# A change to a kernel

A Trainium2 kernel in raw Bass. Each change is traced through the code before it is run; then its result is given, and at the end why.

## The inputs

The reference program's inputs, by name, type and shape:

~~~text
x: float32 [4, 512, 256]
ctx_1024: float32 [4, 512, 256]
L0_xattn_Wq: float32 [256, 256]
L0_xattn_bq: float32 [256]
L0_xattn_Wk: float32 [256, 256]
L0_xattn_bk: float32 [256]
L0_xattn_Wv: float32 [256, 256]
L0_xattn_bv: float32 [256]
L0_xattn_Wo: float32 [256, 256]
L0_xattn_bo: float32 [256]
L0_ffn_w1: float32 [1024, 256]
L0_ffn_b1: float32 [1024]
L0_ffn_w2: float32 [256, 1024]
L0_ffn_b2: float32 [256]
~~~

## The kernel

This version passes the check below. Parts that the changes do not touch are left out, as marked.

~~~python
from contextlib import ExitStack
import numpy as np
import concourse.bass as bass
import concourse.mybir as mybir
F32 = mybir.dt.float32
BF16 = mybir.dt.bfloat16
I16 = mybir.dt.int16
I32 = mybir.dt.int32
ALU = mybir.AluOpType
ACT = mybir.ActivationFunctionType
AX = mybir.AxisListType
P = 128
NB, L, D = 4, 512, 256
H, DK = 16, 16
FF = 1024
NA = L // P
NC = D // P
NK = FF // P
TOPK = 6
NG = 2
GR = NB // NG * H
RE_E, IM_E, RE_O, IM_O = range(4)
NPART = 6
EPS = 1e-5
ABSENT = -3.0e38
SLOT = {0: 0, 3: 1, 2: 2, 1: 3}
# ... lines 27 to 32 left out
    def cos(f, n):
        return np.cos(theta * (np.multiply.outer(f, n) % L))
    def sin(f, n):
        return np.sin(theta * (np.multiply.outer(f, n) % L))
# ... lines 37 to 44 left out
    def im_even(n):
        rows = -c_even * sin(even, n)
        rows[0] = np.cos(np.pi * n) / L
        return rows
# ... lines 49 to 57 left out
def build(nc, x, ctx, wq_t, wkv_t, wo_t, bq, bkv, bo, w1_t, b1, w2_t, b2, c_forward, c_corr, c_out, c_eye, c_parts, out):
    es = ExitStack()
    with es:
        def sb(name, shape, dt=F32):
            return es.enter_context(nc.sbuf_tensor(name, shape, dt))
        def sem(name):
            return es.enter_context(nc.semaphore(name))
# ... lines 65 to 172 left out
        psum = es.enter_context(nc.psum_tensor("psum", [P, 8, L], F32))
        def bank(i):
            return psum[:, i, :]
        K_BANKS, Q_BANKS, A_BANKS = 0, 4, 6
        I_BANKS, O_BANKS, X_BANKS = 6, 2, 4
        M_BANKS = (A_BANKS, 0)
        H_BANKS, Y_BANKS, T_BANKS = 0, 4, 6
        def tile(m, j, back):
            return m - (back - j + NA - 1) // NA, (j - back) % NA, m * NA + (j - back)
        def t_bank(i):
            return bank(T_BANKS + i).bitcast(BF16)
        def x_bank(i):
            return bank(X_BANKS + i).bitcast(BF16)
        def rows(g):
            return slice(g * GR, (g + 1) * GR)
        s = {}
        for name in ("c_fwd_in", "wq_in", "wkv_in", "bias_in", "late_in", "b1_in", "b1_step", "b1_made", "s_full_made", "s_hi_made", "s_part_made", "s_mid_made", "aug_made", "w1_in", "w2_in", "x_in0", "x_in1", "x_in2", "x_in3", "c_in0", "c_in1", "c_in2", "c_in3",
# ... lines 190 to 197 left out
                     "stats2_made", "mv2_made", "xc_made", "xmax_made", "xv_made", "xve_made", "xr_made", "xraw_made", "xm_made", "xinv_made", "xscale_made", "xround", "xq_made", "b2_added",
                     "xt_done", "xt_copied", "h_done", "hid_made", "hss_made", "hmax_made", "hms_made", "hr_made", "hr127_made", "hm_made", "hinv_made", "hdeq_made",
                     "hscale_made", "hround", "hq_made", "ht_done", "ht_copied", "y_done", "y_made",
                     "stored"):
            s[name] = sem(name)
# ... lines 203 to 205 left out
        def by_heads(ap):
            return ap.rearrange("p f (h d) -> p f h d", d=DK)
        block = es.enter_context(nc.Block())
        @block.sync
        def _(sp):
# ... lines 211 to 231 left out
            for n in (2, 3):
                sp.wait_ge(s["cs_made"], n - 1)
                sp.dma_start(ctx_in[:, n % 2], ctx_v[:, n]).then_inc(s[f"c_in{n}"], 16)
            with sp.Fori(0, NB) as m:
                for j in range(NA):
                    sp.wait_ge(s["y_made"], m * NA + (j + 1))
                    sp.dma_start(out_v[:, m, j], res[:, m, j]).then_inc(s["stored"], 16)
            sp.wait_ge(s["stored"], 16 * NA * NB)
        LATE = 5 * 16
        @block.tensor
        def _(pe):
            def spectrum(dst, even, odd, c, done):
                cols = slice(c * P, (c + 1) * P)
                parts = dst.rearrange("q (k f) -> q k f", k=4)
                pe.matmul(parts[:, 0:2, 0:64], even[:, 0, cols], forward[:, 0:128].rearrange("p (k f) -> p k f", k=2),
                          start=True, stop=False)
                pe.matmul(parts[:, 0:2, 64:128], even[:, 1, cols], forward[:, 128:256].rearrange("p (k f) -> p k f", k=2),
                          start=False, stop=False)
                pe.matmul(dst[:, 256:512], odd[:, 0, cols], forward[:, 256:512], start=False, stop=False)
                pe.matmul(dst[:, 256:512], odd[:, 1, cols], forward[:, 512:768], start=False, stop=True).then_inc(done, 1)
            pe.wait_ge(s["c_fwd_in"], 16)
            def transform(n, between=None):
# ... lines 254 to 273 left out
            def kv_spectra(n, fam):
                if fam == 0:
                    pe.wait_ge(s["wkv_in"], 16)
                    pe.wait_ge(s["spec_copied"], n * 4 + 2)
                for part in range(2):
                    ft = 2 * fam + part
                    if n:
                        pe.wait_ge(s["kv_copied"], n * 4 - 3 + ft)
                    for c in range(NC):
                        mm = pe.matmul(bank(K_BANKS + ft), c_f[:, c, ft * P:(ft + 1) * P], wkv[:, c, :],
                                       start=(c == 0), stop=(c == NC - 1))
                    mm.then_inc(s["kv_done"], 1)
            def q_spectra(n, fam):
                if fam == 0:
                    pe.wait_ge(s["wq_in"], 16)
                    pe.wait_ge(s["spec_copied"], n * 4 + 4)
                if n:
                    pe.wait_ge(s["prod_used"], n * 2 - 1 + fam)
                for part in range(2):
                    ft = 2 * fam + part
                    for c in range(NC):
                        mm = pe.matmul(psum[:, Q_BANKS + fam, part * D:(part + 1) * D], x_f[:, c, ft * P:(ft + 1) * P],
                                       wq[:, c, :], start=(c == 0), stop=(c == NC - 1))
                mm.then_inc(s["q_done"], 1)
            def correlate(g):
                pe.wait_ge(s["cross_made"], g * 4 + 4)
                pe.wait_ge(s["late_in"], LATE)
                if g:
                    pe.wait_ge(s["kv_copied"], 4 * NB)
                for ft in range(4):
                    mm = pe.matmul(psum[0:GR, M_BANKS[g], :], cross[:, ft, rows(g)], to_corr[:, ft, :], start=(ft == 0), stop=(ft == 3))
                mm.then_inc(s["corr_done"], 1)
            def turn_g(g):
                pe.wait_ge(s["g_made"], g + 1)
                for a in range(NA):
                    mm = pe.transpose(psum[:, M_BANKS[g] + 1, a * GR:(a + 1) * GR], chosen[:, a * P:(a + 1) * P], eye[0:GR, 0:GR])
                mm.then_inc(s["g_t_done"], 1)
            def spectrum_g(g):
                pe.wait_ge(s["gs_made"], g * 2 + 2)
                gf = psum[:, M_BANKS[g], 0:4 * GR].rearrange("p (k n) -> p k n", k=4)
                r = rows(g)
                for part in range(2):
                    pe.matmul(gf[0:64, part, :], forward[:, part * 64:(part + 1) * 64], g_even[:, 0, r], start=True, stop=True)
                    pe.matmul(gf[64:128, part, :], forward[:, 128 + part * 64:128 + (part + 1) * 64], g_even[:, 1, r], start=True, stop=True)
                for part in range(2):
                    pe.matmul(gf[:, 2 + part, :], forward[:, 256 + part * P:256 + (part + 1) * P], g_odd[:, 0, r], start=True, stop=False)
                    mm = pe.matmul(gf[:, 2 + part, :], forward[:, 512 + part * P:512 + (part + 1) * P], g_odd[:, 1, r], start=False, stop=True)
                mm.then_inc(s["g_f_done"], 1)
            transform(0)
            transform(1)
            transform(2, between=lambda: correlate(0))
            turn_g(0)
            transform(3, between=lambda: spectrum_g(0))
            def inverse(n, c):
                if c == 0:
                    pe.wait_ge(s["out_re_made"], n + 1)
                    pe.wait_ge(s["out_im_made"], n + 1)
                if n:
                    pe.wait_ge(s["at_used"], n * 4 + (c - 3))
                else:
                    pe.wait_ge(s["g_f_copied"], 2)
                for ft in range(4):
                    fam, part = divmod(ft, 2)
                    mm = pe.matmul(psum[:, I_BANKS + c, fam * D:(fam + 1) * D], out_f[:, fam, part, c * P:(c + 1) * P],
                                   to_out[:, ft, :], start=(ft == 0), stop=(ft == 3))
                mm.then_inc(s["at_done"], 1)
            def project(n, half):
                if half == 0:
                    pe.wait_ge(s["at_used"], n * 4 + 2)
                for k in range(2):
                    a = 2 * half + k
                    for c in range(NC):
                        mm = pe.matmul(psum[:, O_BANKS + half, k * D:(k + 1) * D], out_t[:, c, SLOT[a], :], wo[:, c, :],
                                       start=(c == 0), stop=(c == NC - 1))
                mm.then_inc(s["at_done"], 1)
            def turn_x(n):
                pe.wait_ge(s["aug_made"], n + 1)
                pe.wait_ge(s["xq_made"], n + 1)
                if n:
                    pe.wait_ge(s["xt_copied"], n * 2)
                t = x_bank(0).rearrange("p (a c r) -> p a c r", a=NA, c=NC)
                for a in range(NA):
                    for c in range(NC):
                        pe.transpose(t[:, a, c, :], xq[:, a, c * P:(c + 1) * P], eye16[:])
                for a in range(NA):
                    mm = pe.transpose(x_bank(1)[0:NPART, a * P:(a + 1) * P], aug[:, a, :], eye16[:])
                mm.then_inc(s["xt_done"], 1)
            inverse(0, 0)
            inverse(0, 1)
            correlate(1)
            project(0, 0)
            project(0, 1)
            inverse(1, 0)
            inverse(1, 1)
            turn_g(1)
            spectrum_g(1)
            project(1, 0)
            project(1, 1)
            pe.wait_ge(s["consts"], 3)
            for n in (2, 3):
                inverse(n, 0)
                inverse(n, 1)
                turn_x(n - 2)
                project(n, 0)
                project(n, 1)
            def up(m, j, first=False):
                _, _, t = tile(m, j, 0)
                if j == 0:
                    pe.wait_ge(s["xt_copied"], m * 2 + 2)
                if not first or j >= 2:
                    pe.wait_ge(s["hid_made"], t - 1)
                for half in range(2):
                    cols = slice(half * L, (half + 1) * L)
                    dst = bank(H_BANKS + 2 * (j % 2) + half)
                    for c in range(NC):
                        pe.matmul(dst, xq_t[:, m, j, c, :], w1q[:, c, cols], start=(c == 0), stop=False)
                    mm = pe.matmul(dst, aug_t[:, m, j, :], b1_rows[:, cols], start=False, stop=True)
                mm.then_inc(s["h_done"], 1)
            def turn_h(m, j, first=False):
                m, j, t = tile(m, j, 2)
                pe.wait_ge(s["hq_made"], t + 1)
                if not first or j >= 2:
                    pe.wait_ge(s["ht_copied"], t - 1)
                for k in range(NK):
                    mm = pe.transpose(t_bank(j % 2)[:, k * P:(k + 1) * P], hq[:, j % 2, k * P:(k + 1) * P], eye16[:])
                mm.then_inc(s["ht_done"], 1)
            def down(m, j):
                m, j, t = tile(m, j, 3)
                pe.wait_ge(s["ht_copied"], t + 1)
                for k in range(NK):
                    mm = pe.matmul(psum[:, Y_BANKS + j % 2, 0:D], hq_t[:, j % 2, k, :], w2q[:, k, :],
                                   start=(k == 0), stop=(k == NK - 1))
                mm.then_inc(s["y_done"], 1)
            pe.wait_ge(s["w_quantised"], 2)
            pe.wait_ge(s["b1_made"], 1)
            pe.wait_ge(s["at_used"], 4 * NB)
            up(0, 0, True)
            up(0, 1, True)
            turn_x(2)
            up(0, 2, True)
            turn_h(0, 2, True)
            up(0, 3, True)
            pe.wait_ge(s["xt_copied"], 2 * NB - 2)
            down(0, 3)
            turn_h(0, 3, True)
            pe.wait_ge(s["y_made"], 1)
            turn_x(3)
            with pe.Fori(1, NB) as m:
                for j in range(NA):
                    up(m, j)
                    if j == 0:
                        pe.wait_ge(s["xt_copied"], 2 * NB)
                    down(m, j)
                    turn_h(m, j)
            down(NB, 0)
            turn_h(NB, 0)
            down(NB, 1)
            turn_h(NB, 1)
            down(NB, 2)
        @block.scalar
        def _(act):
            def copy_spectra(n, k):
                for c in range(NC):
                    act.wait_ge(s["spec_done"], n * 4 + (2 * k + c + 1))
                    act.copy((c_f, x_f)[k][:, c, :], bank(A_BANKS + c)).then_inc(s["spec_copied"], 1)
            def copy_kv(n, ft):
                act.wait_ge(s["kv_done"], n * 4 + (ft + 1))
                act.copy(kv_f[:, n, ft, :], bank(K_BANKS + ft)).then_inc(s["kv_copied"], 1)
            def exponents(g):
                act.wait_ge(s["neg_made"], g + 1)
                act.wait_ge(s["corr_copied"], g + 1)
                act.activation(expd[:], corr[:, 0:L], ACT.Exp, bias=neg_top[:, 0:1]).then_inc(s["exp_made"], 1)
            def copy_g(g):
                act.wait_ge(s["g_t_done"], g + 1)
                act.copy(g_t[:, :, rows(g)], psum[:, M_BANKS[g] + 1, 0:NA * GR].rearrange("p (a n) -> p a n", a=NA)).then_inc(s["g_t_copied"], 1)
            act.wait_ge(s["consts"], 1)
            act.activation(warm[:], half_neg[:, 0:1], ACT.Exp)
            for n in range(NB):
                copy_spectra(n, 0)
                if n:
                    copy_spectra(n, 1)
                for ft in range(4):
                    copy_kv(n, ft)
                if n == 0:
                    copy_spectra(n, 1)
                if n == 2:
                    exponents(0)
                    copy_g(0)
            def inverse_copy(n, c):
                act.wait_ge(s["at_done"], n * 4 + (c + 1))
                act.copy(pm[:, c], psum[:, I_BANKS + c, 0:2 * P]).then_inc(s["pm_copied"], 1)
            def centre(n):
                act.wait_ge(s["mv2_made"], n + 1)
                if n:
                    act.wait_ge(s["xround"], n)
                for a in range(NA):
                    ins = act.activation(xc[:, a, :], res[:, n, a, :], ACT.Identity, bias=mv[:, a, 0:1], scale=-1.0)
                ins.then_inc(s["xc_made"], 1)
            def copy_x(n):
                act.wait_ge(s["xt_done"], n + 1)
                act.copy(aug_t[:, n].rearrange("k a r -> k (a r)").bitcast(I32), x_bank(1)[0:NPART, 0:NA * P].bitcast(I32)).then_inc(s["xt_copied"], 1)
                act.copy(xq_t[:, n].rearrange("p a c r -> p (a c r)").bitcast(I32), x_bank(0).bitcast(I32)).then_inc(s["xt_copied"], 1)
            inverse_copy(0, 0)
            inverse_copy(0, 1)
            exponents(1)
            act.activation(warm[:], half_neg[:, 0:1], ACT.Gelu)
            inverse_copy(1, 0)
            inverse_copy(1, 1)
            copy_g(1)
            centre(0)
            for n in (2, 3):
                inverse_copy(n, 0)
                inverse_copy(n, 1)
                centre(n - 1)
                copy_x(n - 2)
            def gelu(m, j, first=False):
                _, _, t = tile(m, j, 0)
                act.wait_ge(s["h_done"], t + 1)
                if not first:
                    act.wait_ge(s["hq_made"], t - 3)
                hb = psum[:, H_BANKS + 2 * (j % 2):H_BANKS + 2 * (j % 2) + 2, :].rearrange("p k n -> p (k n)")
                act.activation(hid[j], hb, ACT.Gelu, scale=xdeq[:, m, j:j + 1]).then_inc(s["hid_made"], 1)
                act.wait_ge(s["hid_made"], t + 1)
                act.activation(hsquare, hid[j], ACT.Square, scale=FF ** -0.5, accum_out=hss[:, j:j + 1]).then_inc(s["hss_made"], 1)
            def copy_h(m, j, first=False):
                m, j, t = tile(m, j, 2)
                act.wait_ge(s["ht_done"], t + 1)
                if not first:
                    act.wait_ge(s["y_done"], t - 1)
                act.copy(hq_t[:, j % 2].rearrange("p k r -> p (k r)").bitcast(I32), t_bank(j % 2).bitcast(I32)).then_inc(s["ht_copied"], 1)
            gelu(0, 0, True)
            gelu(0, 1, True)
            copy_x(2)
            gelu(0, 2, True)
            copy_h(0, 2, True)
            gelu(0, 3, True)
            copy_h(0, 3, True)
            copy_x(3)
            with act.Fori(1, NB) as m:
                for j in range(NA):
                    gelu(m, j)
                    copy_h(m, j)
            copy_h(NB, 0)
            copy_h(NB, 1)
        @block.vector
        def _(dve):
            def normalise(n):
                for a in range(NA):
                    ins = dve.bn_stats(stats[:, a, :], res[:, n, a, :])
                ins.then_inc(s["stats_made"], 1)
                dve.wait_ge(s["stats_made"], n + 1)
                for a in range(NA):
                    ins = dve.bn_aggr(mv[:, a, :], stats[:, a, :])
                ins.then_inc(s["mv_made"], 1)
                dve.wait_ge(s["rstd_made"], n + 1)
                for a in range(NA):
                    ins = dve.tensor_scalar(xn[:, a, :], res[:, n, a, :], mv[:, a, 0:1], rstd[:, a:a + 1], ALU.subtract, ALU.mult)
                ins.then_inc(s["xn_made"], 1)
            def combine_x(n):
                dve.wait_ge(s["xn_made"], n + 1)
                dve.tensor_tensor(x_sum[:], xn[:, 0:2, :], xn[:, 2:4, :], ALU.add).then_inc(s["x_sum_made"], 1)
                if n:
                    dve.wait_ge(s["spec_done"], n * 4)
                dve.tensor_tensor(x_odd[:], xn[:, 0:2, :], xn[:, 2:4, :], ALU.subtract)
                dve.wait_ge(s["x_sum_made"], n + 1)
                dve.tensor_tensor(x_even[:, 0, :], x_sum[:, 0, :], x_sum[:, 1, :], ALU.add)
                dve.tensor_tensor(x_even[:, 1, :], x_sum[:, 0, :], x_sum[:, 1, :], ALU.subtract).then_inc(s["xs_made"], 1)
            def multiply(n):
                for fam in range(2):
                    q = psum[:, Q_BANKS + fam, :].rearrange("p (k d) -> p k d", k=2)
                    k_re, k_im = kv_f[:, n, 2 * fam, 0:D], kv_f[:, n, 2 * fam + 1, 0:D]
                    dve.wait_ge(s["q_done"], n * 2 + (fam + 1))
                    if fam == 0:
                        dve.scalar_tensor_tensor(q[0:1, 0, :], bq_row[:], float(L), q[0:1, 0, :], ALU.mult, ALU.add).then_inc(s["q_biased"], 1)
                        dve.wait_ge(s["kv_biased"], n + 1)
                        dve.wait_ge(s["q_biased"], n + 1)
                    dve.wait_ge(s["kv_copied"], n * 4 + (2 * fam + 2))
                    dve.tensor_tensor(prod[:, 0:2, :], q, kv_f[:, n, 2 * fam:2 * fam + 2, 0:D], ALU.mult)
                    dve.tensor_tensor(prod[:, 2, :], q[:, 1, :], k_re, ALU.mult)
                    dve.tensor_tensor(prod[:, 3, :], q[:, 0, :], k_im, ALU.mult).then_inc(s["prod_made"], 1)
                    dve.wait_ge(s["prod_made"], n * 2 + (fam + 1))
                    dve.tensor_reduce(prod_sum[:, fam, :, bass.ds(n * H, H)], prod[:].rearrange("p k (h d) -> p k h d", d=DK),
                                      AX.X, ALU.add).then_inc(s["prod_used"], 1)
                    dve.wait_ge(s["prod_used"], n * 2 + (fam + 1))
            dve.memset(half_neg[:], -0.5)
            dve.memset(eps[:], EPS)
            dve.memset(eps1[:], 1.0 + EPS)
            dve.memset(eps2[:], EPS * EPS)
            dve.memset(c127[:], 127.0)
            dve.memset(ones[:], 1.0)
            dve.memset(one_neg[:], -1.0).then_inc(s["consts"], 1)
            dve.memset(corr[:, L:L + 2], ABSENT).then_inc(s["consts"], 1)
            def sum_weights():
                for k, (w, arrived) in enumerate(((w1f, s["w1_in"]), (w2f, s["w2_in"]))):
                    dve.wait_ge(arrived, 16)
                    dve.tensor_reduce(wsum[:, k:k + 1], w[:], AX.X, ALU.add, apply_absolute_value=True).then_inc(s["wabs_made"], 1)
            def quantise_weights():
                dve.wait_ge(s["wtot_made"], 1)
                dve.tensor_scalar(wmean[:], wtot[:], 1.0 / (D * FF), 1e-5, ALU.mult, ALU.max).then_inc(s["wmean_made"], 1)
                dve.wait_ge(s["wmean_made"], 1)
                dve.tensor_scalar(wdeq[:], wmean[:], 1.0 / 127.0, None, ALU.mult).then_inc(s["wdeq_made"], 1)
                dve.wait_ge(s["wdeq_made"], 1)
                dve.reciprocal(winv[:], wdeq[:, 0:1])
                dve.reciprocal(wscale[:], wmean[:]).then_inc(s["wscale_made"], 1)
                dve.wait_ge(s["wscale_made"], 1)
                for k, (w, wq_) in enumerate(((w1f, w1q), (w2f, w2q))):
                    dve.tensor_scalar(wround, w[:], wscale[:, k:k + 1], 1.0, ALU.mult, ALU.min).then_inc(s["w_step"], 1)
                    dve.wait_ge(s["w_step"], k + 1)
                    dve.tensor_scalar(wq_[:].rearrange("p c n -> p (c n)"), wround, -1.0, None, ALU.max).then_inc(s["w_quantised"], 1)
                    dve.wait_ge(s["w_quantised"], k + 1)
            def part_b1():
                dve.wait_ge(s["b1_in"], 32)
                dve.tensor_copy(b1_part[:], b1_all[:]).then_inc(s["b1_step"], 1)
                dve.wait_ge(s["b1_step"], 1)
                dve.scalar_tensor_tensor(b1_all[:], b1_part[:], parts[:, 0:1], b1_all[:], ALU.mult, ALU.add).then_inc(s["b1_step"], 1)
                dve.wait_ge(s["b1_step"], 2)
                dve.tensor_copy(b1_part[:], b1_all[:]).then_inc(s["b1_step"], 1)
                dve.wait_ge(s["b1_step"], 3)
                dve.scalar_tensor_tensor(b1_rows[:], b1_part[:], parts[:, 1:2], b1_all[:], ALU.mult, ALU.add).then_inc(s["b1_made"], 1)
            def cross_spectra(g):
                r = rows(g)
                e_re, e_im = cross[:, RE_E:RE_O + 1:2, r], cross[:, IM_E:IM_O + 1:2, r]
                dve.tensor_tensor(e_re, prod_sum[:, :, 0, r], prod_sum[:, :, 1, r], ALU.add).then_inc(s["cross_made"], 1)
                dve.tensor_tensor(e_im, prod_sum[:, :, 2, r], prod_sum[:, :, 3, r], ALU.subtract).then_inc(s["cross_made"], 1)
                dve.wait_ge(s["cross_made"], g * 4 + 2)
                dve.tensor_copy(cross[0:1, RE_E, r], prod_sum[0:1, 0, 0, r]).then_inc(s["cross_made"], 1)
                dve.tensor_copy(cross[0:1, IM_E, r], prod_sum[0:1, 0, 1, r]).then_inc(s["cross_made"], 1)
            def choose(g):
                dve.wait_ge(s["corr_done"], g + 1)
                dve.tensor_copy(corr[:, 0:L], psum[0:GR, M_BANKS[g], :]).then_inc(s["corr_copied"], 1)
                dve.wait_ge(s["corr_copied"], g + 1)
                dve.max(top[:], corr[:, 0:L]).then_inc(s["max_made"], 1)
                dve.wait_ge(s["max_made"], g + 1)
                dve.tensor_scalar(neg_top[:], top[:, 0:1], -1.0, None, ALU.mult).then_inc(s["neg_made"], 1)
                dve.memset(top[:, TOPK:8], ABSENT).then_inc(s["sent_made"], 1)
                dve.wait_ge(s["sent_made"], g + 1)
                dve.match_replace(rest[:], top[:], corr[:], -1.0e38).then_inc(s["rest_made"], 1)
                dve.wait_ge(s["rest_made"], g + 1)
                dve.tensor_tensor(rest[:, 0:L], corr[:, 0:L], rest[:, 0:L], ALU.not_equal).then_inc(s["mask_made"], 1)
            def weigh(g):
                dve.wait_ge(s["mask_made"], g + 1)
                dve.wait_ge(s["exp_made"], g + 1)
                dve.tensor_tensor_reduce(out=expd[:], in0=expd[:], in1=rest[:, 0:L], scale=1.0, scalar=0.0,
                                         op0=ALU.mult, op1=ALU.add, accum_out=gsum[:]).then_inc(s["gsum_made"], 1)
                dve.wait_ge(s["gsum_made"], g + 1)
                dve.reciprocal(grec[:], gsum[:]).then_inc(s["grec_made"], 1)
                dve.wait_ge(s["grec_made"], g + 1)
                dve.tensor_scalar(chosen[:], expd[:], grec[:, 0:1], None, ALU.mult).then_inc(s["g_made"], 1)
            def combine_g(g):
                r = rows(g)
                dve.wait_ge(s["g_t_copied"], g + 1)
                dve.tensor_tensor(g_sum[:, :, r], g_t[:, 0:2, r], g_t[:, 2:4, r], ALU.add).then_inc(s["g_sum_made"], 1)
                dve.tensor_tensor(g_odd[:, :, r], g_t[:, 0:2, r], g_t[:, 2:4, r], ALU.subtract).then_inc(s["gs_made"], 1)
                dve.wait_ge(s["g_sum_made"], g + 1)
                dve.tensor_tensor(g_even[:, 0, r], g_sum[:, 0, r], g_sum[:, 1, r], ALU.add)
                dve.tensor_tensor(g_even[:, 1, r], g_sum[:, 0, r], g_sum[:, 1, r], ALU.subtract).then_inc(s["gs_made"], 1)
            def copy_g_spectrum(g):
                r = rows(g)
                dve.wait_ge(s["g_f_done"], g + 1)
                gf = psum[:, M_BANKS[g], 0:4 * GR].rearrange("p (f k n) -> p f k n", f=2, k=2)
                dve.tensor_copy(g_re[:, :, r], gf[:, :, 0, :]).then_inc(s["g_f_copied"], 1)
                dve.tensor_copy(g_im[:, :, r], gf[:, :, 1, :]).then_inc(s["g_f_copied"], 1)
                dve.wait_ge(s["g_f_copied"], g * 2 + 2)
                dve.tensor_copy(g_rx[:, :, r], g_re[:, :, r]).then_inc(s["g_ready"], 1)
                dve.wait_ge(s["g_ready"], g * 3 + 1)
                dve.tensor_copy(g_rx[0:1, 0, r], g_im[0:1, 0, r]).then_inc(s["g_ready"], 1)
                dve.wait_ge(s["g_ready"], g * 3 + 2)
                dve.memset(g_im[0:1, 0, r], 0.0).then_inc(s["g_ready"], 1)
            def g_of(g, n):
                return g[:, :, bass.ds(n * H, H)].unsqueeze(3).broadcast_to([P, 2, H, DK])
            def v_of(n, part):
                return by_heads(kv_f[:, n, part:part + 3:2, D:2 * D])
            def out_re_products(n):
                if n % (NB // NG) == 0:
                    dve.wait_ge(s["g_ready"], n // (NB // NG) * 3 + 3)
                if n:
                    dve.wait_ge(s["out_re_made"], n)
                dve.tensor_tensor(by_heads(m_a[:]), v_of(n, 0), g_of(g_re, n), ALU.mult)
                dve.tensor_tensor(by_heads(m_b[:]), v_of(n, 1), g_of(g_im, n), ALU.mult).then_inc(s["m_ab"], 1)
            def out_re(n):
                dve.wait_ge(s["m_ab"], n + 1)
                if n:
                    dve.wait_ge(s["at_done"], n * 4 - 2)
                dve.tensor_tensor(out_f[:, :, 0, :], m_a[:], m_b[:], ALU.subtract).then_inc(s["out_re_made"], 1)
            def inverse_out(n, c):
                dve.wait_ge(s["pm_copied"], n * 2 + (c + 1))
                odd = psum[:, I_BANKS + c, 2 * P:4 * P]
                dve.tensor_tensor(out_t[:, c, 0:2].rearrange("p a t -> p (a t)"), pm[:, c], odd, ALU.add)
                dve.tensor_tensor(out_t[:, c, 2:4].rearrange("p a t -> p (a t)"), pm[:, c], odd, ALU.subtract).then_inc(s["at_used"], 1)
            def add_residual(n, half):
                dve.wait_ge(s["at_done"], n * 4 + (3 + half))
                if half == 0:
                    dve.wait_ge(s["res_made"], n + 1)
                x1 = res[:, n, 2 * half:2 * half + 2, :].rearrange("p a d -> p (a d)")
                dve.tensor_tensor(x1, x1, bank(O_BANKS + half), ALU.add).then_inc(s["at_used"], 1)
            def stats2(n):
                dve.wait_ge(s["at_used"], n * 4 + 4)
                for a in range(NA):
                    ins = dve.bn_stats(stats[:, a, :], res[:, n, a, :])
                ins.then_inc(s["stats2_made"], 1)
            def mean_var2(n):
                dve.wait_ge(s["stats2_made"], n + 1)
                if n:
                    dve.wait_ge(s["xv_made"], n)
                for a in range(NA):
                    ins = dve.bn_aggr(mv[:, a, :], stats[:, a, :])
                ins.then_inc(s["mv2_made"], 1)
            def row_max(n):
                dve.wait_ge(s["xc_made"], n + 1)
                dve.tensor_reduce(xmax[:], xc[:], AX.X, ALU.max, apply_absolute_value=True).then_inc(s["xmax_made"], 1)
            def x_raw(n):
                dve.wait_ge(s["xmax_made"], n + 1)
                dve.wait_ge(s["xr_made"], n + 1)
                dve.tensor_tensor(xraw[:], xmax[:], xr[:], ALU.mult).then_inc(s["xraw_made"], 1)
            def x_clip(n):
                dve.wait_ge(s["xraw_made"], n + 1)
                dve.tensor_scalar(xm[:], xraw[:], 1e-5, None, ALU.max).then_inc(s["xm_made"], 1)
            def x_inverse(n):
                dve.wait_ge(s["xm_made"], n + 1)
                if n:
                    dve.wait_ge(s["s_full_made"], n)
                dve.reciprocal(xinv[:], xm[:]).then_inc(s["xinv_made"], 1)
                dve.tensor_scalar(xdeq[:, n], xm[:], wdeq[:, 0:1], None, ALU.mult)
            def x_scale(n):
                dve.wait_ge(s["xinv_made"], n + 1)
                dve.scalar_tensor_tensor(xscale[:], xinv[:], -127.0, xr[:], ALU.mult, ALU.mult).then_inc(s["xscale_made"], 1)
            def quantise_x(n):
                dve.wait_ge(s["xscale_made"], n + 1)
                if n:
                    dve.wait_ge(s["xq_made"], n)
                for a in range(NA):
                    ins = dve.tensor_scalar(xround[:, a, :], xc[:, a, :], xscale[:, a:a + 1], None, ALU.mult)
                ins.then_inc(s["xround"], 1)
                dve.wait_ge(s["xround"], n + 1)
                if n:
                    dve.wait_ge(s["xt_done"], n)
                dve.tensor_copy(xq[:].rearrange("p a d -> p (a d)"), xround[:].rearrange("p a d -> p (a d)")).then_inc(s["xq_made"], 1)
            def residual(n):
                if n:
                    x_raw(n - 1)
                add_residual(n, 0)
                if n:
                    x_clip(n - 1)
                add_residual(n, 1)
                if n:
                    x_inverse(n - 1)
                stats2(n)
                if n:
                    x_scale(n - 1)
            dve.wait_ge(s["c_in0"], 16)
            dve.tensor_tensor(c_sum[:], ctx_in[:, 0, 0:2, :], ctx_in[:, 0, 2:4, :], ALU.add).then_inc(s["c_sum_made"], 1)
            dve.tensor_tensor(c_odd[:], ctx_in[:, 0, 0:2, :], ctx_in[:, 0, 2:4, :], ALU.subtract)
            dve.wait_ge(s["c_sum_made"], 1)
            dve.tensor_tensor(c_even[:, 0, :], c_sum[:, 0, :], c_sum[:, 1, :], ALU.add)
            dve.tensor_tensor(c_even[:, 1, :], c_sum[:, 0, :], c_sum[:, 1, :], ALU.subtract).then_inc(s["cs_made"], 1)
            dve.wait_ge(s["x_in0"], 16)
            normalise(0)
            combine_x(0)
            dve.wait_ge(s["bias_in"], 48)
            dve.tensor_scalar(bkv_dc[:], bkv_row[:], float(L), None, ALU.mult).then_inc(s["bkv_made"], 1)
            dve.wait_ge(s["x_in1"], 16)
            normalise(1)
            combine_x(1)
            sum_weights()
            multiply(0)
            dve.wait_ge(s["x_in2"], 16)
            normalise(2)
            combine_x(2)
            quantise_weights()
            multiply(1)
            cross_spectra(0)
            dve.wait_ge(s["x_in3"], 16)
            normalise(3)
            choose(0)
            weigh(0)
            combine_x(3)
            dve.wait_ge(s["late_in"], LATE)
            dve.tensor_copy(eye16[:], eye[:]).then_inc(s["consts"], 1)
            multiply(2)
            combine_g(0)
            part_b1()
            copy_g_spectrum(0)
            out_re_products(0)
            out_re(0)
            multiply(3)
            cross_spectra(1)
            inverse_out(0, 0)
            inverse_out(0, 1)
            out_re_products(1)
            out_re(1)
            choose(1)
            weigh(1)
            residual(0)
            mean_var2(0)
            combine_g(1)
            inverse_out(1, 0)
            inverse_out(1, 1)
            copy_g_spectrum(1)
            out_re_products(2)
            out_re(2)
            row_max(0)
            residual(1)
            quantise_x(0)
            mean_var2(1)
            for n in (2, 3):
                inverse_out(n, 0)
                inverse_out(n, 1)
                if n + 1 < NB:
                    out_re_products(n + 1)
                row_max(n - 1)
                if n + 1 < NB:
                    out_re(n + 1)
                residual(n)
                quantise_x(n - 1)
                mean_var2(n)
            def hidden_max(m, j):
                _, _, t = tile(m, j, 0)
                dve.wait_ge(s["hid_made"], t + 1)
                dve.tensor_reduce(hmax[:, j:j + 1], hid[j], AX.X, ALU.max, apply_absolute_value=True).then_inc(s["hmax_made"], 1)
            def quantise_h(m, j, first=False):
                m, j, t = tile(m, j, 1)
                dve.wait_ge(s["hscale_made"], t + 1)
                dve.tensor_scalar(hround[:, j % 2, :], hid[j], hscale[:, j:j + 1], None, ALU.mult).then_inc(s["hround"], 1)
                dve.wait_ge(s["hround"], t + 1)
                if not first or j >= 2:
                    dve.wait_ge(s["ht_done"], t - 1)
                dve.tensor_copy(hq[:, j % 2, :], hround[:, j % 2, :]).then_inc(s["hq_made"], 1)
            def finish(m, j):
                m, j, t = tile(m, j, 3)
                dve.wait_ge(s["y_done"], t + 1)
                dve.wait_ge(s["hdeq_made"], t + 1)
                dve.wait_ge(s["b2_added"], t + 1)
                dve.scalar_tensor_tensor(res[:, m, j, :], psum[:, Y_BANKS + j % 2, 0:D], hdeq[:, j:j + 1],
                                         res[:, m, j, :], ALU.mult, ALU.add).then_inc(s["y_made"], 1)
            hidden_max(0, 0)
            dve.wait_ge(s["mv2_made"], NB)
            for a in range(NA):
                ins = dve.tensor_scalar(xc[:, a, :], res[:, NB - 1, a, :], mv[:, a, 0:1], -1.0, ALU.subtract, ALU.mult)
            ins.then_inc(s["xc_made"], 1)
            hidden_max(0, 1)
            quantise_h(0, 1, True)
            row_max(NB - 1)
            x_raw(NB - 1)
            hidden_max(0, 2)
            x_clip(NB - 1)
            quantise_h(0, 2, True)
            x_inverse(NB - 1)
            finish(0, 3)
            x_scale(NB - 1)
            hidden_max(0, 3)
            quantise_x(NB - 1)
            quantise_h(0, 3, True)
            with dve.Fori(1, NB) as m:
                for j in range(NA):
                    finish(m, j)
                    hidden_max(m, j)
                    quantise_h(m, j)
            finish(NB, 0)
            quantise_h(NB, 0)
            finish(NB, 1)
            finish(NB, 2)
        @block.gpsimd
        def _(pool):
            def layer_rstd(n):
                pool.wait_ge(s["mv_made"], n + 1)
                pool.tensor_scalar(var_all[:], mv[:, :, 1], 1.0, EPS, ALU.mult, ALU.add).then_inc(s["rstd_t"], 1)
                pool.wait_ge(s["rstd_t"], n + 1)
                pool.tensor_tensor(rstd[:], var_all[:], half_neg[:], ALU.pow).then_inc(s["rstd_made"], 1)
            def combine(n, p):
                pool.tensor_tensor(c_sum[:], ctx_in[:, p, 0:2, :], ctx_in[:, p, 2:4, :], ALU.add).then_inc(s["c_sum_made"], 1)
                if n:
                    pool.wait_ge(s["spec_done"], n * 4 - 2)
                pool.tensor_tensor(c_odd[:], ctx_in[:, p, 0:2, :], ctx_in[:, p, 2:4, :], ALU.subtract)
                pool.wait_ge(s["c_sum_made"], n + 1)
                pool.tensor_tensor(c_even[:, 0, :], c_sum[:, 0, :], c_sum[:, 1, :], ALU.add)
                pool.tensor_tensor(c_even[:, 1, :], c_sum[:, 0, :], c_sum[:, 1, :], ALU.subtract).then_inc(s["cs_made"], 1)
            def bias_kv(n):
                pool.wait_ge(s["kv_copied"], n * 4 + 1)
                row = kv_f[0:1, n, RE_E, :]
                pool.tensor_tensor(row, row, bkv_dc[:], ALU.add).then_inc(s["kv_biased"], 1)
            def bias_res(n):
                pool.wait_ge(s["xn_made"], n + 1)
                pool.tensor_tensor(res[:, n], res[:, n], bo_all[:].unsqueeze(1).broadcast_to([P, NA, D]), ALU.add).then_inc(s["res_made"], 1)
            pool.wait_ge(s["consts"], 1)
            layer_rstd(0)
            for n in range(NB):
                if n + 1 < NB:
                    layer_rstd(n + 1)
                if n == 0:
                    pool.wait_ge(s["bkv_made"], 1)
                bias_kv(n)
                if n + 1 < NB:
                    pool.wait_ge(s[f"c_in{n + 1}"], 16)
                    combine(n + 1, (n + 1) % 2)
                if n == 0:
                    pool.wait_ge(s["wabs_made"], 2)
                    pool.partition_all_reduce(wtot[:], wsum[:], P, bass.bass_isa.ReduceOp.add).then_inc(s["wtot_made"], 1)
                bias_res(n)
            def g_of(g, n):
                return g[:, :, bass.ds(n * H, H)].unsqueeze(3).broadcast_to([P, 2, H, DK])
            def v_of(n, part):
                return by_heads(kv_f[:, n, part:part + 3:2, D:2 * D])
            def out_im_products(n):
                if n % (NB // NG) == 0:
                    pool.wait_ge(s["g_ready"], n // (NB // NG) * 3 + 3)
                if n:
                    pool.wait_ge(s["out_im_made"], n)
                pool.tensor_tensor(by_heads(m_c[:]), v_of(n, 1), g_of(g_rx, n), ALU.mult)
                pool.tensor_tensor(by_heads(m_d[:]), v_of(n, 0), g_of(g_im, n), ALU.mult).then_inc(s["m_cd"], 1)
            def out_im(n):
                pool.wait_ge(s["m_cd"], n + 1)
                if n:
                    pool.wait_ge(s["at_done"], n * 4 - 2)
                pool.tensor_tensor(out_f[:, :, 1, :], m_c[:], m_d[:], ALU.add).then_inc(s["out_im_made"], 1)
            def h_math(m, j, first=False):
                p = slice(j, j + 1)
                _, _, t = tile(m, j, 0)
                pool.wait_ge(s["hss_made"], t + 1)
                pool.tensor_tensor(hms[:, p], hss[:, p], eps[:, 0:1], ALU.add).then_inc(s["hms_made"], 1)
                pool.wait_ge(s["hms_made"], t + 1)
                pool.tensor_tensor(hr[:, p], hms[:, p], half_neg[:, 0:1], ALU.pow).then_inc(s["hr_made"], 1)
                pool.wait_ge(s["hmax_made"], t + 1)
                pool.wait_ge(s["hr_made"], t + 1)
                pool.tensor_tensor(hr127[:, p], hr[:, p], c127[:, 0:1], ALU.mult).then_inc(s["hr127_made"], 1)
                pool.tensor_scalar(hm[:, p], hmax[:, p], hr[:, p], 1e-5, ALU.mult, ALU.max).then_inc(s["hm_made"], 1)
                pool.wait_ge(s["hm_made"], t + 1)
                pool.tensor_tensor(hinv[:, p], hm[:, p], one_neg[:, 0:1], ALU.pow).then_inc(s["hinv_made"], 1)
                pool.wait_ge(s["hr127_made"], t + 1)
                pool.wait_ge(s["hinv_made"], t + 1)
                pool.tensor_tensor(hscale[:, p], hinv[:, p], hr127[:, p], ALU.mult).then_inc(s["hscale_made"], 1)
                if not first:
                    pool.wait_ge(s["y_made"], t - 3)
                pool.tensor_tensor(hdeq[:, p], hm[:, p], wdeq[:, 1:2], ALU.mult).then_inc(s["hdeq_made"], 1)
            def x_rms(n):
                pool.wait_ge(s["mv2_made"], n + 1)
                pool.tensor_tensor(xv[:], mv[:, :, 1], eps1[:], ALU.mult).then_inc(s["xv_made"], 1)
                pool.wait_ge(s["xv_made"], n + 1)
                pool.tensor_tensor(xve[:], xv[:], eps2[:], ALU.add).then_inc(s["xve_made"], 1)
                pool.wait_ge(s["xve_made"], n + 1)
                if n:
                    pool.wait_ge(s["xscale_made"], n)
                pool.tensor_tensor(xr[:], xve[:], half_neg[:], ALU.pow).then_inc(s["xr_made"], 1)
            def aug_parts(n):
                pool.wait_ge(s["xinv_made"], n + 1)
                pool.tensor_tensor(s_full[:], xinv[:], winv[:].broadcast_to([P, NA]), ALU.mult).then_inc(s["s_full_made"], 1)
                if n:
                    pool.wait_ge(s["xt_done"], n)
                pool.wait_ge(s["s_full_made"], n + 1)
                pool.tensor_tensor(aug[:, :, 0:3], s_full[:].unsqueeze(2).broadcast_to([P, NA, 3]), ones[:], ALU.mult).then_inc(s["s_hi_made"], 1)
                pool.wait_ge(s["s_hi_made"], n + 1)
                pool.tensor_tensor(s_part[:], s_full[:], aug[:, :, 0], ALU.subtract).then_inc(s["s_part_made"], 1)
                pool.wait_ge(s["s_part_made"], n + 1)
                pool.tensor_tensor(aug[:, :, 3:5], s_part[:].unsqueeze(2).broadcast_to([P, NA, 2]), ones[:, :, 0:2], ALU.mult).then_inc(s["s_mid_made"], 1)
                pool.wait_ge(s["s_mid_made"], n + 1)
                pool.tensor_tensor(aug[:, :, 5], s_part[:], aug[:, :, 3], ALU.subtract).then_inc(s["aug_made"], 1)
            def add_b2(m, j):
                if j == 0:
                    pool.wait_ge(s["xc_made"], m + 1)
                pool.tensor_tensor(res[:, m, j, :], res[:, m, j, :], b2_all[:], ALU.add).then_inc(s["b2_added"], 1)
            pool.wait_ge(s["late_in"], LATE)
            pool.wait_ge(s["w_quantised"], 2)
            for n in (0, 1):
                out_im_products(n)
                out_im(n)
            x_rms(0)
            out_im_products(2)
            out_im(2)
            aug_parts(0)
            out_im_products(3)
            x_rms(1)
            out_im(3)
            aug_parts(1)
            x_rms(2)
            aug_parts(2)
            x_rms(3)
            h_math(0, 0, True)
            add_b2(0, 0)
            h_math(0, 1, True)
            add_b2(0, 1)
            aug_parts(3)
            for j in range(2, NA):
                h_math(0, j, True)
                add_b2(0, j)
            with pool.Fori(1, NB) as m:
                for j in range(NA):
                    h_math(m, j)
                    add_b2(m, j)
def kernel(**inputs):
    import concourse.bacc as bacc
    from concourse.bass_utils import run_bass_kernel_spmd
    def given(name):
        return np.ascontiguousarray(inputs[name])
    def turned(name):
        return np.ascontiguousarray(np.asarray(inputs[name]).T)
    forward, to_corr, to_out, eye, parts = dft_constants()
    arrays = {
        "x": given("x"),
        "ctx": given("ctx_1024"),
        "wq_t": turned("L0_xattn_Wq"),
        "wkv_t": np.concatenate([turned("L0_xattn_Wk"), turned("L0_xattn_Wv")], axis=1),
        "wo_t": turned("L0_xattn_Wo"),
        "bq": given("L0_xattn_bq"),
        "bkv": np.concatenate([given("L0_xattn_bk"), given("L0_xattn_bv")]),
        "bo": given("L0_xattn_bo"),
        "w1_t": turned("L0_ffn_w1"),
        "b1": given("L0_ffn_b1"),
        "w2_t": turned("L0_ffn_w2"),
        "b2": given("L0_ffn_b2"),
        "c_forward": forward,
        "c_corr": to_corr,
        "c_out": to_out,
        "c_eye": eye,
        "c_parts": parts,
    }
    nc = bacc.Bacc("TRN2", target_bir_lowering=False, num_devices=1)
    args = [nc.dram_tensor(f"in_{k}", a.shape, mybir.dt.from_np(a.dtype), kind="ExternalInput").ap() for k, a in arrays.items()]
    out = nc.dram_tensor("out", (NB, L, D), F32, kind="ExternalOutput").ap()
    build(nc, *args, out)
    r = run_bass_kernel_spmd(nc, [{f"in_{k}": a for k, a in arrays.items()}], core_ids=[0])
    return r.results[0]["out"]
~~~

## The check

Each version is built for the chip and then run in the instruction-level simulator with its race detector on. The run must end, and the outputs must be finite and agree with the reference within bounds. A version can fail by a data race, a semaphore race, a deadlock, NaN or inf, wrong values, a read of memory that it has not written, or a refusal by the build. The simulator fills memory that was never written with NaN and refuses most reads of bytes that still belong to an earlier tile.

## Change 1, to the kernel above

~~~diff
--- before.py
+++ after.py
@@ -416,13 +416,17 @@
             pe.wait_ge(s["xt_copied"], 2 * NB - 2)
             down(0, 3)
             turn_h(0, 3, True)
-            pe.wait_ge(s["y_made"], 1)
-            turn_x(3)
-            with pe.Fori(1, NB) as m:
+            for j in range(NA):
+                up(1, j)
+                if j == 0:
+                    pe.wait_ge(s["y_made"], 1)
+                    turn_x(3)
+                    pe.wait_ge(s["xt_copied"], 2 * NB)
+                down(1, j)
+                turn_h(1, j)
+            with pe.Fori(2, NB) as m:
                 for j in range(NA):
                     up(m, j)
-                    if j == 0:
-                        pe.wait_ge(s["xt_copied"], 2 * NB)
                     down(m, j)
                     turn_h(m, j)
             down(NB, 0)
@@ -493,6 +497,8 @@
                     act.wait_ge(s["hq_made"], t - 3)
                 hb = psum[:, H_BANKS + 2 * (j % 2):H_BANKS + 2 * (j % 2) + 2, :].rearrange("p k n -> p (k n)")
                 act.activation(hid[j], hb, ACT.Gelu, scale=xdeq[:, m, j:j + 1]).then_inc(s["hid_made"], 1)
+            def square(m, j):
+                _, _, t = tile(m, j, 0)
                 act.wait_ge(s["hid_made"], t + 1)
                 act.activation(hsquare, hid[j], ACT.Square, scale=FF ** -0.5, accum_out=hss[:, j:j + 1]).then_inc(s["hss_made"], 1)
             def copy_h(m, j, first=False):
@@ -502,17 +508,25 @@
                     act.wait_ge(s["y_done"], t - 1)
                 act.copy(hq_t[:, j % 2].rearrange("p k r -> p (k r)").bitcast(I32), t_bank(j % 2).bitcast(I32)).then_inc(s["ht_copied"], 1)
             gelu(0, 0, True)
+            square(0, 0)
             gelu(0, 1, True)
+            square(0, 1)
             copy_x(2)
-            gelu(0, 2, True)
-            copy_h(0, 2, True)
-            gelu(0, 3, True)
-            copy_h(0, 3, True)
-            copy_x(3)
-            with act.Fori(1, NB) as m:
+            for j in (2, 3):
+                gelu(0, j, True)
+                copy_h(0, j, True)
+                square(0, j)
+            for j in range(NA):
+                gelu(1, j)
+                copy_h(1, j)
+                if j == 0:
+                    copy_x(3)
+                square(1, j)
+            with act.Fori(2, NB) as m:
                 for j in range(NA):
                     gelu(m, j)
                     copy_h(m, j)
+                    square(m, j)
             copy_h(NB, 0)
             copy_h(NB, 1)
         @block.vector
@@ -790,10 +804,12 @@
                 _, _, t = tile(m, j, 0)
                 dve.wait_ge(s["hid_made"], t + 1)
                 dve.tensor_reduce(hmax[:, j:j + 1], hid[j], AX.X, ALU.max, apply_absolute_value=True).then_inc(s["hmax_made"], 1)
-            def quantise_h(m, j, first=False):
+            def quantise_h(m, j):
                 m, j, t = tile(m, j, 1)
                 dve.wait_ge(s["hscale_made"], t + 1)
                 dve.tensor_scalar(hround[:, j % 2, :], hid[j], hscale[:, j:j + 1], None, ALU.mult).then_inc(s["hround"], 1)
+            def whole_h(m, j, first=False):
+                m, j, t = tile(m, j, 1)
                 dve.wait_ge(s["hround"], t + 1)
                 if not first or j >= 2:
                     dve.wait_ge(s["ht_done"], t - 1)
@@ -811,25 +827,30 @@
                 ins = dve.tensor_scalar(xc[:, a, :], res[:, NB - 1, a, :], mv[:, a, 0:1], -1.0, ALU.subtract, ALU.mult)
             ins.then_inc(s["xc_made"], 1)
             hidden_max(0, 1)
-            quantise_h(0, 1, True)
+            quantise_h(0, 1)
+            whole_h(0, 1, True)
             row_max(NB - 1)
             x_raw(NB - 1)
             hidden_max(0, 2)
             x_clip(NB - 1)
-            quantise_h(0, 2, True)
+            quantise_h(0, 2)
             x_inverse(NB - 1)
-            finish(0, 3)
+            whole_h(0, 2, True)
             x_scale(NB - 1)
             hidden_max(0, 3)
+            quantise_h(0, 3)
+            finish(0, 3)
+            whole_h(0, 3, True)
             quantise_x(NB - 1)
-            quantise_h(0, 3, True)
             with dve.Fori(1, NB) as m:
                 for j in range(NA):
-                    finish(m, j)
                     hidden_max(m, j)
                     quantise_h(m, j)
+                    finish(m, j)
+                    whole_h(m, j)
+            quantise_h(NB, 0)
             finish(NB, 0)
-            quantise_h(NB, 0)
+            whole_h(NB, 0)
             finish(NB, 1)
             finish(NB, 2)
         @block.gpsimd
@@ -945,8 +966,8 @@
             aug_parts(1)
             x_rms(2)
             aug_parts(2)
+            h_math(0, 0, True)
             x_rms(3)
-            h_math(0, 0, True)
             add_b2(0, 0)
             h_math(0, 1, True)
             add_b2(0, 1)
~~~

### Trace

1. Hunks in diff order.
- PE: `turn_x(3)` moves from before `up(1, 0)` to after it. The first trip (m = 1) is unrolled with `wait_ge(s["xt_copied"], 2 * NB)` ahead of `down(1, 0)`, and the Fori starts at 2. Touches banks 0-1 (H), 4-5 (X and Y), 6-7 (T); semaphores `xt_copied`, `y_made`, `xt_done`, `ht_done`.
- ACT: `gelu` is split into `gelu` and `square` (`hid`, `hsquare`, `hss`, `hss_made`).
- ACT schedule: `copy_h` goes before `square`. `copy_x(3)` moves into the unrolled trip m = 1, after `copy_h(1, 0)`. The Fori starts at 2.
- DVE: `quantise_h` is split into `quantise_h` (`hround`) and `whole_h` (`hq`, `hq_made`).
- DVE schedule: `finish(0, 3)` goes after `quantise_h(0, 3)`, `quantise_x(NB - 1)` goes after `whole_h(0, 3, True)`, and in the loop `finish` falls between the two halves.
- Pool: `h_math(0, 0, True)` goes before `x_rms(3)`.

2. Tile numbers around the seam. `tile(m, j, back)` gives t = 4m + j - back. `turn_h(0, 2)` has t = 0, `turn_h(0, 3)` t = 1, `turn_h(1, 0)` t = 2. `down(0, 3)` has t = 0 and `down(1, 0)` t = 1. `copy_h(0, 2)`, `copy_h(0, 3)`, `copy_h(1, 0)` have t = 0, 1, 2. `up(1, 0)` and `gelu(1, 0)` have t = 4.

3. Does `up(1, 0)` before `turn_x(3)` overwrite live data or read too early? It waits `xt_copied` >= 4 and `hid_made` >= 3. Banks 0-1 last held tile 2, and `hid_made` = 3 follows the Gelu read of tile 2. `xq_t[:, 1]` and `aug_t[:, 1]` come from `copy_x(1)`, whose second increment makes 4. Banks 0-1 do not meet X banks 4-5. Closed by these two waits.

4. May `turn_x(3)` write banks 4-5 here? Bank 4 held `down(0, 3)`'s result; `pe.wait_ge(s["y_made"], 1)` holds until `finish(0, 3)` has read it. Bank 5 held only `turn_x(2)`'s output, copied before `xt_copied` = 6, which `turn_x(3)` itself waits for. Closed.

5. Does the pool's earlier `h_math(0, 0, True)` cycle with `x_rms(3)`? It needs `hss_made` >= 1 and `hmax_made` >= 1. The first comes from `square(0, 0)` after `gelu(0, 0)`, the second from `hidden_max(0, 0)`, which DVE issues before `mv2_made`-dependent work and before any need for `xr_made` = 4. `up(0, 0)` needs `at_used` = 16, from DVE `residual(3)`, whose `x_raw(2)` needs `xr_made` >= 3 from `x_rms(2)`, still earlier on the pool. No cycle.

6. DVE prologue: can it reach `quantise_x(3)`, which `turn_x(3)` needs? `quantise_h(0, 1)` has t = 0 and needs `hscale_made` >= 1; `quantise_h(0, 2)` needs 2, both from `h_math(0, 0)` and `h_math(0, 1)`. `quantise_h(0, 3)` has t = 2 and needs `hscale_made` >= 3 from `h_math(0, 2)`. That stands after `aug_parts(3)`, which needs `xinv_made` = 4 (`x_inverse(3)`, already issued) and `xt_done` >= 3 (`turn_x(2)`, early on PE). It also needs `hss_made` >= 3, from `square(0, 2)` after `copy_h(0, 2)`, which needs only `ht_done` >= 1, and that comes from `hq_made` >= 1. Good.
`finish(0, 3)` needs `y_done` >= 1 from `down(0, 3)`, which needs `ht_copied` >= 1 and `xt_copied` >= 6; both arrive. `whole_h(0, 3, True)` needs `ht_done` >= 1. Then `quantise_x(3)` runs, `xq_made` = 4. All reachable.

7. Splitting the Gelu from the Square: is `hid` still intact for `square`? `gelu(1, 0)` overwrites `hid[0]` after `hq_made` >= 1, so DVE's quantising of tile 0 is over; `square(0, 0)` is earlier on the same ACT queue, which the Trainium skill's TensorE page calls strict FIFO, and `hq_made` = 1 descends from `hss_made` = 1 through `h_math`. The square's own `hid_made` >= t + 1 wait moved with it. `hss[:, 0]` is rewritten only later still. Closed.

8. Now the seam itself: who raises `xt_copied` to 8, and when? Each `copy_x(n)` adds 2. `copy_x(0)`, `copy_x(1)` and `copy_x(2)` bring 6. Only `copy_x(3)` brings 8. No other printed line increments it.
PE order: `up(1, 0)`, `wait y_made >= 1`, `turn_x(3)`, `wait xt_copied >= 8`, `down(1, 0)`, `turn_h(1, 0)`.
ACT order: `gelu(1, 0)`, `copy_h(1, 0)`, `copy_x(3)`, `square(1, 0)`.

9. What does `copy_h(1, 0)` need? With t = 2, `act.wait_ge(s["ht_done"], t + 1)` asks for 3. `ht_done` is incremented only by `turn_h`, once each. Before PE's `xt_copied` >= 8 wait there are `turn_h(0, 2)` and `turn_h(0, 3)`: the value is 2. The third is `turn_h(1, 0)`, which stands after that wait.
So ACT holds at `ht_done` >= 3 with `copy_x(3)` behind it, and PE holds at `xt_copied` >= 8 with `turn_h(1, 0)` behind it. Could another wait release one of them? The `y_done` >= 1 wait in `copy_h` is met by `down(0, 3)` and does not matter. The waits sit on in-order streams, so neither passes the other. In the former order `copy_x(3)` came before ACT's loop, hence before this `copy_h`, and no cycle arose.

10. Do the other engines stop too? DVE's trip m = 1: `hidden_max(1, 0)` gets `hid_made` >= 5 from `gelu(1, 0)`; `quantise_h(1, 0)` has t = 3 and gets `hscale_made` >= 4, because `square(0, 3)` precedes the stuck copy; `finish(1, 0)` has t = 1 and needs `y_done` >= 2 from `down(1, 0)`, which never runs. Pool's `h_math(1, 0)` needs `hss_made` >= 5 from `square(1, 0)`, also behind. SP waits for `y_made` beyond 1. Everything is idle for ever.

11. Remaining places. In the steady loop from m = 2, `copy_h(m, j)` needs `turn_h(m, j)`, which follows `up(m, j)` and `down(m, j)`; `down(m, j)` needs `ht_copied` of the preceding copy only, so that loop has no cycle of this kind. `whole_h(m, j)` writes `hq[:, j % 2]` after `ht_done` >= t - 1, closed. The parts of `hid`, `hsquare` and `hround` declarations that are left out do not bear on the cycle.

12. Weighing. The moved accesses before the seam are closed by their waits, and no race shows up ahead of it. The cycle in step 9 depends on no timing: `ht_done` stops at 2 and `xt_copied` at 6 on every schedule. The forecast is a deadlock between PE and ACT in the unrolled m = 1, j = 0 trip.

Verdict before the run: it deadlocks (chance of passing: 2 in 100).

### Result

The version deadlocked.

~~~text
DeadlockException: Deadlock detected!
simulate(): machine quiescent with 7 timeline(s) still parked — deadlock:
  Core 0: PE waits for ACT, ACT waits for PE.
  The program has branches, so an instruction said to be still to come may never run.
  Core 0: PE is stuck at I-587 (EventSemaphore, just before kernel.py:404): xt_copied (Sem193) is 6 and must be >= 8. ACT I-1079 (TensorCopy, kernel.py:478) would add 1, but comes 2 instructions after I-1076, where ACT is stuck; 1 more instruction would add to it.
  Core 0: ACT is stuck at I-1076 (EventSemaphore, just before kernel.py:509): ht_done (Sem207) is 2 and must be >= 3. PE I-605 (Matmult, kernel.py:398) would add 1, but comes 17 instructions after I-587, where PE is stuck; 9 more instructions would add to it.
  Core 0: SP is stuck at I-2155 (FusedRegOps, just before kernel.py:238): y_made (Sem210) is 1 and must be >= 2. DVE I-1725 (TensorScalarPtr, kernel.py:822) would add 1, but comes 2 instructions after I-1714, where DVE is stuck; 6 more instructions would add to it.
  Core 0: DVE is stuck at I-1714 (EventSemaphore, just before kernel.py:822): y_done (Sem209) is 1 and must be >= 2. PE I-595 (Matmult, kernel.py:404) would add 1, but comes 8 instructions after I-587, where PE is stuck; 10 more instructions would add to it.
  Core 0: PL is stuck at I-2033 (TensorTensor, kernel.py:913): hss_made (Sem196) is 4 and must be >= 5. ACT I-1082 (Activation, kernel.py:503) would add 1, but comes 4 instructions after I-1076, where ACT is stuck; 7 more instructions would add to it.
~~~

## Trying a fix

Step 9 names it: PE holds at `xt_copied` 6 of 8 and ACT at `ht_done` 2 of 3. `copy_h(1, j)` ahead of `copy_x(3)` is the fault; swapping them keeps `down(1, 0)` guarded, since it writes bank 5, which `copy_x(3)` reads.

~~~diff
--- before.py
+++ after.py
@@ -519,7 +519,7 @@
             for j in range(NA):
                 gelu(1, j)
-                copy_h(1, j)
                 if j == 0:
                     copy_x(3)
+                copy_h(1, j)
                 square(1, j)
             with act.Fori(2, NB) as m:
~~~

`copy_x(3)` then needs only `xt_done` >= 4 from `turn_x(3)`, which PE issues before its wait for 8. That releases `down(1, 0)` and `turn_h(1, 0)`, and then `copy_h(1, 0)`. No count changes. In the loops `finish` still precedes the `whole_h` that lets `down` reuse its bank. The remaining risk is a later race hidden by the stop, perhaps through the left-out declarations of `hid`, `hsquare` and `hround`; it looks small. Chance of passing: 90 in 100.

The patched version passed the check.

The run confirms that the exchanged order lets both engines go on, and no later race or deadlock showed; the patched version was not run on a chip. It is a cure: no wait is loosened and no order is added beyond placing `copy_x(3)` ahead of `copy_h(1, 0)` on ACT. It gives up only that part of the change's order; `turn_x(3)` stays behind `up(1, 0)`. No hunk was tested alone.

## Why change 1 failed

Each engine issues its stream in order, and here each of two engines sits at a wait whose increment lies behind the other's wait. Before the change, `copy_x(3)` stood ahead of ACT's loop, so no `copy_h` of that loop could hold it back.

These are real semaphore waits that no timing can meet, so a chip would hang too (not run). The Trainium skill's hang-debugging page lists an unsatisfiable set of semaphore waits as a cause of hangs.

The trace in hindsight. Steps 8 and 9 decided it and hold: the message shows the two waits that they name. Step 10 is borne out as well, for SP, DVE and Pool.

The patched version, which differs from the failing one only in ACT's order, passed. For the simulator that settles what steps 3, 4, 5, 7 and 11 argued about `up(1, 0)` ahead of `turn_x(3)`, Pool's earlier `h_math(0, 0, True)`, the split of Gelu and Square, and the later loop, taken together. It settles nothing about the chip. The verdict took it that no left-out line raises `xt_copied` or `ht_done`; the values 6 and 2 in the message agree with that. Step 1's list of banks leaves out banks 2-3, which `up(1, 1)` and `up(1, 3)` write; nothing turned on it.

To carry over. When a block that another engine waits for is moved in its own engine's stream, list the waits that now stand before it, with their numbers. Check that none needs an increment which, directly or through further engines, comes only after a wait for that block.
